# A change to a kernel

A Trainium2 kernel in raw Bass. Each change is traced through the code before it is run; then its result is given, and at the end why.

## The inputs

From the reference program:

~~~python
kernel_name = 'mk_flamingo_gated_d1_seqx_r4_0e3946'
~~~

The reference program's inputs, by name, type and shape:

~~~text
x: float32 [4, 512, 512]
ctx_2048: float32 [4, 512, 512]
g_xattn: float32 [1]
g_ffn: float32 [1]
L0_ffn_gate_w: float32 [16, 512]
L0_ffn_gate_b: float32 [16]
L0_ffn_w1: float32 [16, 352, 512]
L0_ffn_b1: float32 [16, 352]
L0_ffn_w2: float32 [16, 512, 352]
L0_ffn_b2: float32 [16, 512]
L0_ffn_w3: float32 [16, 352, 512]
L0_ffn_b3: float32 [16, 352]
L0_ffn_ws1: float32 [704, 512]
L0_ffn_bs1: float32 [704]
L0_ffn_ws2: float32 [512, 704]
L0_ffn_bs2: float32 [512]
L0_ffn_ws3: float32 [704, 512]
L0_ffn_bs3: float32 [704]
~~~

## The kernel

This version passes the check below. Parts that the changes do not touch are left out, as marked.

~~~python
from contextlib import ExitStack
import concourse.bass as bass
from concourse import mybir
F32 = mybir.dt.float32
F32R = mybir.dt.float32r
I32 = mybir.dt.int32
ALU = mybir.AluOpType
ACT = mybir.ActivationFunctionType
AX = mybir.AxisListType
P = 128
NB = 4
BT = 512
NT = BT // P
T = NB * BT
D = 512
KC = D // P
E = 16
TOP_K = 6
H = 352
HS = 704
HID = E * H + HS
CH = -(-HID // P)
W = 3 * D + 2
UNIT = 32
UPC = P // UNIT
UNITS = CH * UPC
UE = H // UNIT
STEPS = CH * NB
BODY = 2 * NB
LOOPS = (STEPS - 2) // BODY
FP8_MAX = 448.0
ACT_EPS = 1e-4
W_EPS = 1e-6
LN_EPS = 1e-5
EXP_MASK = 0x7F800000
FP8_LEAST = 2.0 ** -6
FP8_ROUND = 1.5 * 2.0 ** 20
ABSENT = -1e30
TAKEN = -3e38
T_USES = 2 * NT + 2
SC = 4
GCH = 7 + 2 * NT
X_USES = 2 * NT + 1
def build(nc, t):
    assert H % UNIT == 0 and HS % UNIT == 0 and CH % 2 == 0
    with ExitStack() as ctx:
        def sb(name, shape, dt=F32):
            return ctx.enter_context(nc.sbuf_tensor(name + "_sb", shape, dt))
        def sem(name):
            return ctx.enter_context(nc.semaphore(name))
        xT_hi = sb("xT_hi", [P, KC, T], F32R)
        xT_lo = sb("xT_lo", [P, KC, T], F32R)
# ... lines 53 to 70 left out
        ctx_v = sb("ctx_v", [P, KC * D])
# ... lines 72 to 74 left out
        ctx_s = sb("ctx_s", [P, 4, 16])
        xa = sb("xa", [P, NT, D])
        xm = sh
        xs = sb("xs", [P, 4, 16])
        a_hi, a_lo = h_hi, h_lo
        xb = sb("xb", [P, NT, D])
        stat = sb("stat", [P, 2, NT, 6])
        mv = sb("mv", [P, 2, NT, 2])
        rs = sb("rs", [P, 5, 2, NT])
# ... lines 84 to 90 left out
        cexp = nc.dram_tensor("cexp", [UNITS, T], F32).ap()
        bank = [ctx.enter_context(nc.psum_tensor(f"bank{i}", [P, 512], F32)) for i in range(8)]
        psA, psB, psY = bank[0:2], bank[2:4], bank[4:6]
        psT, psX = bank[6:8], bank[4:6]
        S = {}
        for n in ("gates_in", "x_in", "ctx_in", "set_up", "tanh_done", "gate_hi_done", "gate_lo_done",
                  "cmax", "call", "cscale", "cv", "cm", "cq", "chi", "clo",
                  "st1", "st2", "aggr", "powd", "rstd", "xn1", "xn2", "amax", "xsc", "xv", "xmg", "xq", "xdq",
                  "tp1", "tp2", "t_hi1", "t_hi2", "psT_free", "xmm", "psX_free", "gmm", "gtp", "gch", "gexp", "cwd",
                  "cwtp", "cstored", "bmm",
                  "w_in", "w_hi_done", "w_lo_done", "a_ready", "b_ready", "silu_done",
                  "sc_done", "h_done", "hi_done", "lo_done", "y_ready", "y_free", "stored"):
            S[n] = sem(n)
        SEED, SEEDED = 1, ("tp1", "tp2", "xmm", "gtp", "cwtp", "psT_free", "psX_free")
        c_in = [sem(f"c_in{b}") for b in range(NB)]
        block = ctx.enter_context(nc.Block())
        def val(k, o, per=1, extra=0):
            return k * (BODY * per) + (o * per + extra)
        @block.sync
        def _(sp):
            sp.sem_inc(S["cstored"], 16 * SEED)
            sp.dma_start(y[:, 0:NT, :], t["x"][0:BT].rearrange("(n p) d -> p n d", p=P)).then_inc(S["x_in"], 16)
            sp.dma_start(ctx_v[:].rearrange("p (c n) -> p c n", c=KC),
                         t["ctxT"][0].rearrange("(c p) n -> p c n", p=P)).then_inc(S["ctx_in"], 16)
            sp.dma_start(ident[:], t["ident"]).then_inc(S["gates_in"], 16)
            sp.dma_start(gate_raw[:], t["gate_wT"].rearrange("(c p) e -> p c e", p=P)).then_inc(S["gates_in"], 16)
            sp.dma_start(tanh_g[:, 0:1], t["g_xattn"].partition_broadcast(P)).then_inc(S["gates_in"], 16)
            sp.dma_start(tanh_g[:, 1:2], t["g_ffn"].partition_broadcast(P)).then_inc(S["gates_in"], 16)
            sp.dma_start(gate_bias[:], t["gate_b"].partition_broadcast(P)).then_inc(S["gates_in"], 16)
            sp.dma_start(bias_o[:], t["bias_o"]).then_inc(S["gates_in"], 16)
            sp.dma_start(w_raw[:], t["w_all"][0]).then_inc(S["w_in"], 16)
            x_t = t["x"].rearrange("(b n p) d -> b p n d", p=P, n=NT)
            ctx_t = t["ctxT"].rearrange("b (c p) n -> b p c n", p=P)
            ctx_dst = ctx_v[:].rearrange("p (c n) -> p c n", c=KC)
            def spread_c(b):
                sp.wait_ge(S["psT_free"], SEED + T_USES * (b + 1))
                cols = bass.ds(b * BT, BT)
                sp.dma_start(cexp[0:E * UE, cols].rearrange("(e u) n -> e u n", u=UE),
                             cwT[0:E, :].unsqueeze(1).broadcast_to([E, UE, BT])).then_inc(S["cstored"], 16)
                sp.dma_start(cexp[E * UE:UNITS, cols].rearrange("(e u) n -> e u n", e=1),
                             cwT[E:E + 1, :].unsqueeze(1).broadcast_to([1, UNITS - E * UE, BT])
                             ).then_inc(S["cstored"], 16)
            with sp.Fori(0, NB - 1) as b:
                sp.wait_ge(S["x_in"], 16 * (b + 1))
                sp.dma_start(y[:, bass.ds((b + 1) * NT, NT), :], x_t[bass.ds(b + 1, 1)].squeeze(0)
                             ).then_inc(S["x_in"], 16)
                sp.wait_ge(S["clo"], b + 1)
                sp.dma_start(ctx_dst, ctx_t[bass.ds(b + 1, 1)].squeeze(0)).then_inc(S["ctx_in"], 16)
                spread_c(b)
            spread_c(NB - 1)
            sp.wait_ge(S["cstored"], 16 * SEED + 32 * NB)
            def load_c(g, b):
                src = cexp[bass.ds(g * UPC, UPC), b * BT:(b + 1) * BT]
                sp.dma_start(c_bc[:, b, :], src.unsqueeze(1).broadcast_to([UPC, UNIT, BT])
                             ).then_inc(c_in[b], 16)
            for b in range(NB):
                load_c(0, b)
            def step(k, o):
                b, g = o % NB, k * 2 + o // NB
                sp.wait_ge(S["sc_done"], val(k, o, 1, 1))
                load_c(g + 1, b)
                if b == 2:
                    sp.wait_ge(S["w_lo_done"], g + 2)
                    sp.dma_start(w_raw[:], t["w_all"][bass.ds(g + 2, 1)].squeeze(0)).then_inc(S["w_in"], 16)
            sp.wait_ge(S["w_lo_done"], 1)
            sp.dma_start(w_raw[:], t["w_all"][1]).then_inc(S["w_in"], 16)
            step(0, 0)
            step(0, 1)
            with sp.Fori(0, LOOPS) as k:
                for o in range(2, BODY + 2):
                    step(k, o)
            for o in range(BODY * LOOPS + 2, STEPS - NB):
                sp.wait_ge(S["sc_done"], o + 1)
                load_c(o // NB + 1, o % NB)
            out_t = t["out"].rearrange("(b n p) d -> b p n d", p=P, n=NT)
            for b in range(NB):
                sp.wait_ge(S["y_free"], 2 + NT * (STEPS - NB + b + 1))
                sp.dma_start(out_t[b], y[:, b * NT:(b + 1) * NT, :]).then_inc(S["stored"], 16)
            sp.wait_ge(S["stored"], 16 * NB)
        def wait_apart(e, name, value):
            register = e.to_reg(value)
            e.wait_ge(S["set_up"], 5)
            e.wait_ge(S[name], register)
        def prep(e, name, b, n, per):
            e.wait_ge(S[name], b * per + n + (SEED if name in SEEDED else 0))
        def rounds(e, round_):
            round_(0, True, False)
            with e.Fori(1, NB) as r:
                round_(r, True, True)
            round_(NB, False, True)
        @block.gpsimd
        def _(pool):
            pool.memset(const_half[:], -0.5).then_inc(S["set_up"], 1)
            pool.memset(biased[:], ABSENT).then_inc(S["set_up"], 1)
            pool.memset(gate_hi[:].bitcast(F32), 0.0).then_inc(S["set_up"], 1)
            pool.memset(gate_lo[:].bitcast(F32), 0.0).then_inc(S["set_up"], 1)
            pool.memset(mv[:], 1.0).then_inc(S["set_up"], 1)
            pool.wait_ge(S["set_up"], 5)
            cv16 = ctx_v[:].rearrange("p (q n) -> p q n", n=P)
            def round_(r, first, second):
                wait_apart(pool, "aggr", r + 1)
                pool.tensor_scalar(rs[:, 0], mv[:, :, :, 1], LN_EPS, None, ALU.add).then_inc(S["powd"], 1)
                prep(pool, "powd", r, 1, 2)
                pool.tensor_tensor(rs[:, 1], rs[:, 0], const_half[:], ALU.pow).then_inc(S["powd"], 1)
                if not first:
                    return
                wait_apart(pool, "cmax", r + 1)
                pool.partition_all_reduce(ctx_s[:, 1, :], ctx_s[:, 0, :], P, bass.bass_isa.ReduceOp.max
                                          ).then_inc(S["call"], 1)
                prep(pool, "cscale", r, SC, SC)
                pool.tensor_tensor(cv16, cv16, ctx_s[:, 2, :].unsqueeze(2).broadcast_to([P, 16, P]), ALU.mult
                                   ).then_inc(S["cv"], 1)
                prep(pool, "xmg", r, 2, 2)
                for i in range(NT):
                    pool.tensor_tensor(xa[:, i, :], xa[:, i, :], xm[:, i, :], ALU.add).then_inc(S["xq"], 1)
                for i in range(NT):
                    prep(pool, "xq", r, i + 1, 2 * NT)
                    pool.tensor_tensor(xa[:, i, :], xa[:, i, :], xm[:, i, :], ALU.subtract).then_inc(S["xq"], 1)
                prep(pool, "cm", r, 2, 2)
                pool.tensor_tensor(ctx_v[:], ctx_v[:], ctx_m[:], ALU.add).then_inc(S["cq"], 1)
                prep(pool, "cq", r, 1, 3)
                pool.tensor_tensor(ctx_v[:], ctx_v[:], ctx_m[:], ALU.subtract).then_inc(S["cq"], 1)
                prep(pool, "cq", r, 2, 3)
                pool.tensor_tensor(cv16, cv16, ctx_s[:, 3, :].unsqueeze(2).broadcast_to([P, 16, P]), ALU.mult
                                   ).then_inc(S["cq"], 1)
            rounds(pool, round_)
            def split_lo(g, j):
                pool.wait_ge(S["w_hi_done"], 2 * g + 2)
                pool.tensor_tensor(w_lo[j][:], w_raw[:, 0:3 * D], w_hi[j][:].bitcast(F32), ALU.subtract
                                   ).then_inc(S["w_lo_done"], 1)
            def step(k, o, last=False):
                b, j = o % NB, o % 2
                pool.wait_ge(S["silu_done"], val(k, o, 1, 1))
                pool.wait_ge(c_in[b], (k * 2 + o // NB + 1) * 16)
                pool.tensor_tensor(silu[:, j, :], silu[:, j, :], c_bc[:, b, :], ALU.mult).then_inc(S["sc_done"], 1)
                if b == 2 and not last:
                    split_lo(k * 2 + o // NB + 1, (o // NB + 1) % 2)
            split_lo(0, 0)
            step(0, 0)
            step(0, 1)
            with pool.Fori(0, LOOPS) as k:
                for o in range(2, BODY + 2):
                    step(k, o)
            for o in range(BODY * LOOPS + 2, STEPS):
                step(0, o, last=o >= STEPS - NB)
        @block.scalar
        def _(act):
            def copy(out, in_):
                return nc.scalar.activation(out, in_, ACT.Copy)
            def split_hi(j):
                copy(bias_h[:, j, :], w_raw[:, 3 * D:W]).then_inc(S["w_hi_done"], 1)
                copy(w_hi[j][:], w_raw[:, 0:3 * D]).then_inc(S["w_hi_done"], 1)
            act.wait_ge(S["gates_in"], 16 * 6)
            nc.scalar.activation(tanh_g[:], tanh_g[:], ACT.Tanh).then_inc(S["tanh_done"], 1)
            act.wait_ge(S["set_up"], 5)
            copy(gate_hi[:, :, 0:E], gate_raw[:]).then_inc(S["gate_hi_done"], 1)
            act.wait_ge(S["w_in"], 16)
            split_hi(0)
            def round_(r, first, second):
                b = r - 1
                for i in range(NT if second else 0):
                    prep(act, "tp1", b, i + 1, NT)
                    act.wait_ge(S["xmm"], SEED + b * NT + max(i - 1, 0))
                    copy(a_hi[i % 2][:], psT[i % 2][:]).then_inc(S["t_hi1"], 1)
                prep(act, "rstd", r, 5, 5)
                for half, dst in ((1, xb), (0, xa)):
                    if not (second if half else first):
                        continue
                    act.wait_ge(S["tp2" if half else "tp1"], SEED + b * NT if half else SEED + r * NT)
                    for i in range(NT):
                        row = (b if half else r) * NT + i
                        nc.scalar.activation(dst[:, i, :], y[:, bass.ds(row, 1), :].squeeze(1), ACT.Identity,
                                             bias=rs[:, 4, half, i:i + 1], scale=rs[:, 3, half, i:i + 1]
                                             ).then_inc(S["xn2" if half else "xn1"], 1)
                if second:
                    for i in range(NT):
                        prep(act, "tp2", b, i + 1, NT)
                        copy(xT_hi[:, :, bass.ds(b * BT + i * P, P)],
                             psT[i % 2][:].rearrange("p (c n) -> p c n", c=KC)).then_inc(S["t_hi2"], 1)
                    prep(act, "gmm", b, 1, 1)
                    act.wait_ge(S["gtp"], SEED + b)
                    copy(score[:], psX[0][0:E, :]).then_inc(S["psX_free"], 1)
                    act.wait_ge(S["psT_free"], SEED + b * T_USES + 2 * NT + 1)
                    nc.scalar.activation(gt[:, 1], gt[:, 0], ACT.Exp).then_inc(S["gexp"], 1)
                if first:
                    for i in range(NT):
                        prep(act, "xq", r, NT + i + 1, 2 * NT)
                        for c in range(KC):
                            q = xa[:, i, c * P:(c + 1) * P]
                            nc.scalar.activation(q, q, ACT.Copy, scale=xs[:, 3, i * KC + c:i * KC + c + 1]
                                                 ).then_inc(S["xdq"], 1)
                if second:
                    prep(act, "cwtp", b, 1, 1)
                    act.wait_ge(S["cstored"], 16 * SEED + b * 32)
                    act.wait_ge(S["psX_free"], SEED + b * X_USES)
                    copy(cwT[:], psT[1][0:E + 1, :]).then_inc(S["psT_free"], 1)
                if first:
                    prep(act, "cq", r, 3, 3)
                    act.wait_ge(S["xmm"], SEED + r * NT)
                    copy(ctx_hi[:].rearrange("p c n -> p (c n)"), ctx_v[:]).then_inc(S["chi"], 1)
            rounds(act, round_)
            def step(k, o, last=False):
                b, j = o % NB, o % 2
                g = k * 2 + o // NB
                act.wait_ge(S["a_ready"], val(k, o, 1, 1))
                if o > 1:
                    act.wait_ge(S["h_done"], val(k, o, 1, -1))
                nc.scalar.activation(silu[:, j, :], psA[j][:], ACT.Silu, bias=bias_h[:, (o // NB) % 2, 0:1]
                                     ).then_inc(S["silu_done"], 1)
                if b == 1 and not last:
                    act.wait_ge(S["w_in"], g * 16 + 32)
                    if o > 1:
                        act.wait_ge(S["y_ready"], g * (NB * NT))
                    split_hi((o // NB + 1) % 2)
                act.wait_ge(S["h_done"], val(k, o, 1, 1))
                if o > 1:
                    act.wait_ge(S["y_ready"], val(k, o, NT, -NT))
                copy(h_hi[j][:], h32[:, j, :]).then_inc(S["hi_done"], 1)
            step(0, 0)
            step(0, 1)
# ... lines 311 to 316 left out
        def _(dve):
            V = nc.vector
# ... lines 319 to 325 left out
            V.tensor_copy(cw[:, :, E:E + 1], tanh_g[:, 1:2].unsqueeze(1).broadcast_to([P, NT, 1])
                          ).then_inc(S["gate_lo_done"], 1)
            def scales(s, name, b):
                prep(dve, name, b, 1, SC)
                V.reciprocal(s[:, 2, :], s[:, 1, :]).then_inc(S[name], 1)
                V.tensor_scalar(s[:, 3, :], s[:, 1, :], 1.0 / FP8_MAX, None, ALU.mult).then_inc(S[name], 1)
                prep(dve, name, b, 2, SC)
                V.tensor_scalar(s[:, 2, :], s[:, 2, :], FP8_MAX, None, ALU.mult).then_inc(S[name], 1)
                prep(dve, name, b, SC, SC)
            def magic(v, m, name, b):
                V.tensor_scalar(m[:].bitcast(I32), v[:].bitcast(I32), EXP_MASK, None, ALU.bitwise_and
                                ).then_inc(S[name], 1)
                prep(dve, name, b, 1, 2)
                V.tensor_scalar(m[:], m[:], FP8_LEAST, FP8_ROUND, ALU.max, ALU.mult).then_inc(S[name], 1)
            xa16 = xa[:].rearrange("p i (c n) -> p (i c) n", n=P)
            cv16 = ctx_v[:].rearrange("p (q n) -> p q n", n=P)
            def round_(r, first, second):
                b = r - 1
                def row(n, i):
                    return y[:, bass.ds(n * NT + i, 1), :].squeeze(1)
                def attention_lo(i):
                    prep(dve, "t_hi1", b, i + 1, NT)
                    dve.wait_ge(S["xmm"], SEED + b * NT + max(i - 1, 0))
                    V.tensor_tensor(a_lo[i % 2][:], psT[i % 2][:],
                                    a_hi[i % 2][:].bitcast(F32), ALU.subtract
                                    ).then_inc(S["psT_free"], 1)
                def residual(i):
                    prep(dve, "xmm", b, i + 1, NT)
                    V.scalar_tensor_tensor(row(b, i), psX[i % 2][:], tanh_g[:, 0:1], row(b, i), ALU.mult, ALU.add
                                           ).then_inc(S["psX_free"], 1)
                def ctx_maxima():
                    dve.wait_ge(S["ctx_in"], (r + 1) * 16)
                    V.tensor_reduce(ctx_s[:, 0, :], cv16, AX.X, ALU.max, apply_absolute_value=True
                                    ).then_inc(S["cmax"], 1)
                def x_statistics():
                    dve.wait_ge(S["x_in"], (r + 1) * 16)
                    for i in range(NT):
                        V.bn_stats(stat[:, 0, i, :], row(r, i)).then_inc(S["st1"], 1)
                if second:
                    attention_lo(0)
                    attention_lo(1)
                if first:
                    ctx_maxima()
                if second:
# ... lines 370 to 372 left out
                    attention_lo(3)
                    residual(2)
                if first:
                    x_statistics()
                if second:
                    residual(3)
                    for i in range(NT):
                        wait_apart(dve, "psX_free", SEED + b * X_USES + i + 1)
                        V.bn_stats(stat[:, 1, i, :], row(b, i)).then_inc(S["st2"], 1)
                for half, n in ((0, r), (1, b)):
                    if not (second if half else first):
                        continue
                    for i in range(NT):
                        wait_apart(dve, "st2" if half else "st1", n * NT + i + 1)
                        last = V.bn_aggr(mv[:, half, i, :], stat[:, half, i, :])
                last.then_inc(S["aggr"], 1)
                if first:
                    prep(dve, "call", r, 1, 1)
                    V.tensor_scalar(ctx_s[:, 1, :], ctx_s[:, 1, :], W_EPS, None, ALU.max).then_inc(S["cscale"], 1)
                    scales(ctx_s, "cscale", r)
                prep(dve, "powd", r, 2, 2)
                V.tensor_tensor(rs[:, 2], rs[:, 1], rs[:, 1], ALU.mult).then_inc(S["rstd"], 1)
                prep(dve, "rstd", r, 1, 5)
                V.tensor_tensor(rs[:, 2], rs[:, 2], rs[:, 0], ALU.mult).then_inc(S["rstd"], 1)
                prep(dve, "rstd", r, 2, 5)
                V.tensor_scalar(rs[:, 2], rs[:, 2], -0.5, 1.5, ALU.mult, ALU.add).then_inc(S["rstd"], 1)
                prep(dve, "rstd", r, 3, 5)
                V.tensor_tensor(rs[:, 3], rs[:, 1], rs[:, 2], ALU.mult).then_inc(S["rstd"], 1)
                prep(dve, "rstd", r, 4, 5)
                V.scalar_tensor_tensor(rs[:, 4], mv[:, :, :, 0], -1.0, rs[:, 3], ALU.mult, ALU.mult
                                       ).then_inc(S["rstd"], 1)
                def expert_lo(i):
                    prep(dve, "t_hi2", b, i + 1, NT)
                    cols = bass.ds(b * BT + i * P, P)
                    V.tensor_tensor(xT_lo[:, :, cols], psT[i % 2][:].rearrange("p (c n) -> p c n", c=KC),
                                    xT_hi[:, :, cols].bitcast(F32), ALU.subtract).then_inc(S["psT_free"], 1)
                if first:
                    prep(dve, "xn1", r, NT, NT)
                    V.tensor_reduce(xs[:, 0, :], xa16, AX.X, ALU.max, apply_absolute_value=True
                                    ).then_inc(S["amax"], 1)
                    prep(dve, "amax", r, 1, 1)
                    V.tensor_scalar(xs[:, 1, :], xs[:, 0, :], ACT_EPS, None, ALU.max).then_inc(S["xsc"], 1)
                    scales(xs, "xsc", r)
                if second:
                    expert_lo(0)
                    expert_lo(1)
                if first:
                    V.tensor_tensor(xa16, xa16, xs[:, 2, :].unsqueeze(2).broadcast_to([P, 16, P]), ALU.mult
                                    ).then_inc(S["xv"], 1)
                if second:
                    expert_lo(2)
                    expert_lo(3)
                if first:
                    prep(dve, "xv", r, 1, 1)
                    magic(xa, xm, "xmg", r)
                    prep(dve, "cv", r, 1, 1)
                    magic(ctx_v, ctx_m, "cm", r)
                if second:
                    routing(b)
                    for i in range(NT):
# ... lines 433 to 435 left out
                if first:
                    prep(dve, "chi", r, 1, 1)
                    V.tensor_tensor(ctx_lo[:].rearrange("p c n -> p (c n)"), ctx_v[:],
                                    ctx_hi[:].rearrange("p c n -> p (c n)").bitcast(F32), ALU.subtract
                                    ).then_inc(S["clo"], 1)
            def routing(b):
                prep(dve, "gtp", b, 1, 1)
                ps = psT[0][:, 0:NT * E].rearrange("p (i e) -> p i e", e=E)
                V.tensor_reduce(g1[:, 0, :], ps, AX.X, ALU.max).then_inc(S["gch"], 1)
                prep(dve, "gch", b, 1, GCH)
                V.tensor_tensor(gt[:, 0], ps, g1[:, 0, :].unsqueeze(2).broadcast_to([P, NT, E]), ALU.subtract
                                ).then_inc(S["psT_free"], 1)
                prep(dve, "gexp", b, 1, 1)
                V.tensor_reduce(g1[:, 1, :], gt[:, 1], AX.X, ALU.add).then_inc(S["gch"], 1)
                prep(dve, "gch", b, 2, GCH)
                V.reciprocal(g1[:, 2, :], g1[:, 1, :]).then_inc(S["gch"], 1)
# ... lines 452 to 455 left out
                V.tensor_tensor(biased[:, 0, :, 0:E], gt[:, 2], gate_bias[:].unsqueeze(1).broadcast_to([P, NT, E]),
                                ALU.add).then_inc(S["gch"], 1)
                wait_apart(dve, "gch", b * GCH + 5)
                for i in range(NT):
                    V.max(top8[:, i, :], biased[:, 0, i, 0:E]).then_inc(S["gch"], 1)
                prep(dve, "gch", b, 5 + NT, GCH)
                V.memset(top8[:, :, TOP_K:8], ABSENT).then_inc(S["gch"], 1)
# ... lines 463 to 469 left out
                prep(dve, "gch", b, 7 + 2 * NT, GCH)
                dve.wait_ge(S["cwtp"], SEED + b)
                V.tensor_scalar(cw[:, :, 0:E], gt[:, 0], tanh_g[:, 1:2], None, ALU.mult).then_inc(S["cwd"], 1)
            rounds(dve, round_)
            dve.wait_ge(S["psX_free"], SEED + X_USES * NB)
            dve.nop().then_inc(S["y_free"], 2)
            def add_out(k, o, i):
                dve.wait_ge(S["y_ready"], val(k, o, NT, -NT + i + 1))
                q = ((o - 1) % NB) * NT + i
                V.tensor_tensor(y[:, q, :], psY[i % 2][:], y[:, q, :], ALU.add).then_inc(S["y_free"], 1)
            def step(k, o):
                j = o % 2
# ... lines 482 to 488 left out
                V.scalar_tensor_tensor(h32[:, j, :], psB[j][:], bias_h[:, (o // NB) % 2, 1:2],
                                       silu[:, j, :], ALU.add, ALU.mult).then_inc(S["h_done"], 1)
                if o > 0:
                    add_out(k, o, 2)
# ... lines 493 to 507 left out
        def _(pe):
            def three(out, a_hi, a_lo, b_hi, b_lo, start, stop):
                nc.tensor.matmul(out, a_hi, b_hi, start=start, stop=False)
                nc.tensor.matmul(out, a_hi, b_lo, start=False, stop=False)
                return nc.tensor.matmul(out, a_lo, b_hi, start=False, stop=stop)
            pe.wait_ge(S["gates_in"], 16 * 6)
            pe.wait_ge(S["gate_lo_done"], 2)
            def round_(r, first, second):
                if not second:
                    return
                b = r - 1
                def t_free(n):
                    pe.wait_ge(S["psT_free"], SEED + b * T_USES + max(n - 1, 0))
                def x_free(n):
                    pe.wait_ge(S["psX_free"], SEED + b * X_USES + max(n - 1, 0))
                def transposes(i, src, name, per, signal, use):
                    prep(pe, name, b, per * (i + 1), per * NT)
                    t_free(use)
                    for c in range(KC):
                        last = nc.tensor.transpose(psT[i % 2][:, c * P:(c + 1) * P],
                                                   src[:, i, c * P:(c + 1) * P], ident[:])
                    last.then_inc(S[signal], 1)
                def attend(i):
                    prep(pe, "psT_free", b, i + 1, T_USES)
                    prep(pe, "clo", b, 1, 1)
                    x_free(i)
                    for c in range(KC):
                        last = three(psX[i % 2][:], a_hi[i % 2][:, c * P:(c + 1) * P], a_lo[i % 2][:, c * P:(c + 1) * P], ctx_hi[:, c, :],
                                     ctx_lo[:, c, :], c == 0, c == KC - 1)
                    last.then_inc(S["xmm"], 1)
                for i in range(NT):
                    transposes(i, xa, "xdq", KC, "tp1", i)
                    if i:
                        attend(i - 1)
                attend(NT - 1)
                for i in range(NT):
                    transposes(i, xb, "xn2", 1, "tp2", NT + i)
                pe.wait_ge(S["psT_free"], SEED + b * T_USES + 2 * NT)
                x_free(NT)
                cols = bass.ds(b * BT, BT)
                for c in range(KC):
                    last = three(psX[0][:], gate_hi[:, c, :], gate_lo[:, c, :], xT_hi[:, c, cols],
                                 xT_lo[:, c, cols], c == 0, c == KC - 1)
                last.then_inc(S["gmm"], 1)
                wait_apart(pe, "psX_free", SEED + b * X_USES + NT + 1)
                for i in range(NT):
                    last = nc.tensor.transpose(psT[0][:, i * E:(i + 1) * E], score[:, i * P:(i + 1) * P],
                                               ident[0:E, 0:E])
                last.then_inc(S["gtp"], 1)
                prep(pe, "cwd", b, 1, 1)
                for i in range(NT):
                    last = nc.tensor.transpose(psT[1][0:E + 1, i * P:(i + 1) * P], cw[:, i, :], ident[:])
                last.then_inc(S["cwtp"], 1)
                prep(pe, "psT_free", b, T_USES, T_USES)
                for i in range(NT):
                    x_free(NT + 1 + i)
                    nc.tensor.matmul(psX[(i + 1) % 2][:], cwT[:, i * P:(i + 1) * P], bias_o[:], start=True,
                                     stop=True).then_inc(S["bmm"], 1)
            rounds(pe, round_)
            def up(k, o, which):
                j, w, b = o % 2, (o // NB) % 2, o % NB
                out = (psA, psB)[which][j]
                if o > 1:
                    pe.wait_ge(S["h_done" if which else "silu_done"], val(k, o, 1, -1))
                for c in range(KC):
                    cols = slice(which * D + c * P, which * D + (c + 1) * P)
                    tok = slice(b * BT, (b + 1) * BT)
                    last = three(out[:], w_hi[w][:, cols], w_lo[w][:, cols], xT_hi[:, c, tok], xT_lo[:, c, tok],
                                 c == 0, c == KC - 1)
                last.then_inc(S["b_ready" if which else "a_ready"], 1)
            def down(k, o, i):
                j, w = (o - 1) % 2, ((o - 1) // NB) % 2
                pe.wait_ge(S["y_free"], val(k, o, NT, -NT + i + 1))
                tok = slice(i * P, (i + 1) * P)
                last = three(psY[i % 2][:], h_hi[j][:, tok], h_lo[j][:, tok], w_hi[w][:, 2 * D:3 * D],
                             w_lo[w][:, 2 * D:3 * D], True, True)
                return last
            def step(k, o):
                if o % NB == 0:
                    pe.wait_ge(S["w_lo_done"], k * 2 + o // NB + 1)
                up(k, o, 0)
                if o > 0:
                    pe.wait_ge(S["lo_done"], val(k, o))
                    down(k, o, 0).then_inc(S["y_ready"], 1)
                    down(k, o, 1).then_inc(S["y_ready"], 1)
                up(k, o, 1)
                if o > 0:
                    down(k, o, 2).then_inc(S["y_ready"], 1)
                    down(k, o, 3).then_inc(S["y_ready"], 1)
# ... lines 597 to 601 left out
            for o in range(BODY * LOOPS + 2, STEPS):
                step(0, o)
            pe.wait_ge(S["lo_done"], STEPS)
            for i in range(NT):
                down(0, STEPS, i).then_inc(S["y_ready"], 1)
_OUT = (NB, BT, D)
def kernel(x, ctx_2048, g_xattn, g_ffn, L0_ffn_gate_w, L0_ffn_gate_b, L0_ffn_w1, L0_ffn_b1, L0_ffn_w2, L0_ffn_b2,
# ... lines 609 to 612 left out
    def rows(experts, shared):
        a = np.concatenate([np.asarray(experts).reshape(E * H, -1), np.asarray(shared).reshape(HS, -1)])
        return np.concatenate([a, np.zeros((CH * P - HID, a.shape[1]), a.dtype)])
    def up(w):
        return w.reshape(CH, P, KC, P).transpose(0, 3, 2, 1).reshape(CH, P, D)
# ... lines 618 to 633 left out
    t = {n: nc.dram_tensor(n, a.shape, mybir.dt.from_np(a.dtype), kind="ExternalInput").ap()
         for n, a in arrays.items()}
    t["out"] = nc.dram_tensor("out", (T, D), F32, kind="ExternalOutput").ap()
# ... lines 637 to 640 left out
~~~

## The check

Each version is built for the chip and then run in the instruction-level simulator with its race detector on. The run must end, and the outputs must be finite and agree with the reference within bounds. A version can fail by a data race, a semaphore race, a deadlock, NaN or inf, wrong values, a read of memory that it has not written, or a refusal by the build. The simulator fills memory that was never written with NaN and refuses most reads of bytes that still belong to an earlier tile.

## Change 1, to the kernel above

~~~diff
--- before.py
+++ after.py
@@ -94,7 +94,7 @@
         psT, psX = bank[6:8], bank[4:6]
         S = {}
         for n in ("gates_in", "x_in", "ctx_in", "set_up", "tanh_done", "gate_hi_done", "gate_lo_done",
-                  "cmax", "call", "cscale", "cv", "cm", "cq", "chi", "clo",
+                  "cmax", "call", "cscale", "cv", "cm", "cq", "cdq", "chi", "clo",
                   "st1", "st2", "aggr", "powd", "rstd", "xn1", "xn2", "amax", "xsc", "xv", "xmg", "xq", "xdq",
                   "tp1", "tp2", "t_hi1", "t_hi2", "psT_free", "xmm", "psX_free", "gmm", "gtp", "gch", "gexp", "cwd",
                   "cwtp", "cstored", "bmm",
@@ -174,10 +174,11 @@
         def prep(e, name, b, n, per):
             e.wait_ge(S[name], b * per + n + (SEED if name in SEEDED else 0))
         def rounds(e, round_):
-            round_(0, True, False)
-            with e.Fori(1, NB) as r:
-                round_(r, True, True)
-            round_(NB, False, True)
+            round_(0, True, False, True)
+            with e.Fori(1, NB - 1) as r:
+                round_(r, True, True, True)
+            round_(NB - 1, True, True, False)
+            round_(NB, False, True, False)
         @block.gpsimd
         def _(pool):
             pool.memset(const_half[:], -0.5).then_inc(S["set_up"], 1)
@@ -186,33 +187,31 @@
             pool.memset(gate_lo[:].bitcast(F32), 0.0).then_inc(S["set_up"], 1)
             pool.memset(mv[:], 1.0).then_inc(S["set_up"], 1)
             pool.wait_ge(S["set_up"], 5)
-            cv16 = ctx_v[:].rearrange("p (q n) -> p q n", n=P)
-            def round_(r, first, second):
+            def power(r):
                 wait_apart(pool, "aggr", r + 1)
                 pool.tensor_scalar(rs[:, 0], mv[:, :, :, 1], LN_EPS, None, ALU.add).then_inc(S["powd"], 1)
                 prep(pool, "powd", r, 1, 2)
                 pool.tensor_tensor(rs[:, 1], rs[:, 0], const_half[:], ALU.pow).then_inc(S["powd"], 1)
+            def round_(r, first, second, after):
+                if first:
+                    wait_apart(pool, "cmax", r + 1)
+                    pool.partition_all_reduce(ctx_s[:, 1, :], ctx_s[:, 0, :], P, bass.bass_isa.ReduceOp.max
+                                              ).then_inc(S["call"], 1)
+                power(r + 1)
                 if not first:
                     return
-                wait_apart(pool, "cmax", r + 1)
-                pool.partition_all_reduce(ctx_s[:, 1, :], ctx_s[:, 0, :], P, bass.bass_isa.ReduceOp.max
-                                          ).then_inc(S["call"], 1)
-                prep(pool, "cscale", r, SC, SC)
-                pool.tensor_tensor(cv16, cv16, ctx_s[:, 2, :].unsqueeze(2).broadcast_to([P, 16, P]), ALU.mult
-                                   ).then_inc(S["cv"], 1)
                 prep(pool, "xmg", r, 2, 2)
-                for i in range(NT):
-                    pool.tensor_tensor(xa[:, i, :], xa[:, i, :], xm[:, i, :], ALU.add).then_inc(S["xq"], 1)
-                for i in range(NT):
-                    prep(pool, "xq", r, i + 1, 2 * NT)
-                    pool.tensor_tensor(xa[:, i, :], xa[:, i, :], xm[:, i, :], ALU.subtract).then_inc(S["xq"], 1)
+                for i in range(0, NT, 2):
+                    for k, op in ((0, ALU.add), (2, ALU.subtract)):
+                        for j in (i, i + 1):
+                            if k:
+                                prep(pool, "xq", r, 2 * i + j - i + 1, 2 * NT)
+                            pool.tensor_tensor(xa[:, j, :], xa[:, j, :], xm[:, j, :], op).then_inc(S["xq"], 1)
                 prep(pool, "cm", r, 2, 2)
                 pool.tensor_tensor(ctx_v[:], ctx_v[:], ctx_m[:], ALU.add).then_inc(S["cq"], 1)
-                prep(pool, "cq", r, 1, 3)
+                prep(pool, "cq", r, 1, 2)
                 pool.tensor_tensor(ctx_v[:], ctx_v[:], ctx_m[:], ALU.subtract).then_inc(S["cq"], 1)
-                prep(pool, "cq", r, 2, 3)
-                pool.tensor_tensor(cv16, cv16, ctx_s[:, 3, :].unsqueeze(2).broadcast_to([P, 16, P]), ALU.mult
-                                   ).then_inc(S["cq"], 1)
+            power(0)
             rounds(pool, round_)
             def split_lo(g, j):
                 pool.wait_ge(S["w_hi_done"], 2 * g + 2)
@@ -246,23 +245,35 @@
             copy(gate_hi[:, :, 0:E], gate_raw[:]).then_inc(S["gate_hi_done"], 1)
             act.wait_ge(S["w_in"], 16)
             split_hi(0)
-            def round_(r, first, second):
+            def blockwise(x, scale, q):
+                for c in q:
+                    v = x[:, c * P:(c + 1) * P]
+                    last = nc.scalar.activation(v, v, ACT.Copy, scale=scale[:, c:c + 1])
+                return last
+            xa_flat = xa[:].rearrange("p i d -> p (i d)")
+            def normalise(dst, n, half, i):
+                nc.scalar.activation(dst[:, i, :], y[:, bass.ds(n * NT + i, 1), :].squeeze(1), ACT.Identity,
+                                     bias=rs[:, 4, half, i:i + 1], scale=rs[:, 3, half, i:i + 1]
+                                     ).then_inc(S["xn2" if half else "xn1"], 1)
+            def round_(r, first, second, after):
                 b = r - 1
-                for i in range(NT if second else 0):
-                    prep(act, "tp1", b, i + 1, NT)
-                    act.wait_ge(S["xmm"], SEED + b * NT + max(i - 1, 0))
-                    copy(a_hi[i % 2][:], psT[i % 2][:]).then_inc(S["t_hi1"], 1)
-                prep(act, "rstd", r, 5, 5)
-                for half, dst in ((1, xb), (0, xa)):
-                    if not (second if half else first):
-                        continue
-                    act.wait_ge(S["tp2" if half else "tp1"], SEED + b * NT if half else SEED + r * NT)
+                if first:
+                    prep(act, "rstd", r, 5, 5)
+                for i in range(NT):
+                    if second:
+                        prep(act, "tp1", b, i + 1, NT)
+                        act.wait_ge(S["xmm"], SEED + b * NT + max(i - 1, 0))
+                        copy(a_hi[i % 2][:], psT[i % 2][:]).then_inc(S["t_hi1"], 1)
+                    if first:
+                        normalise(xa, r, 0, i)
+                if first:
+                    prep(act, "cscale", r, SC, SC)
+                    blockwise(ctx_v, ctx_s[:, 2, :], range(16)).then_inc(S["cv"], 1)
+                if second:
+                    prep(act, "rstd", r + 1, 5, 5)
+                    act.wait_ge(S["tp2"], SEED + b * NT)
                     for i in range(NT):
-                        row = (b if half else r) * NT + i
-                        nc.scalar.activation(dst[:, i, :], y[:, bass.ds(row, 1), :].squeeze(1), ACT.Identity,
-                                             bias=rs[:, 4, half, i:i + 1], scale=rs[:, 3, half, i:i + 1]
-                                             ).then_inc(S["xn2" if half else "xn1"], 1)
-                if second:
+                        normalise(xb, b, 1, i)
                     for i in range(NT):
                         prep(act, "tp2", b, i + 1, NT)
                         copy(xT_hi[:, :, bass.ds(b * BT + i * P, P)],
@@ -274,18 +285,17 @@
                     nc.scalar.activation(gt[:, 1], gt[:, 0], ACT.Exp).then_inc(S["gexp"], 1)
                 if first:
                     for i in range(NT):
-                        prep(act, "xq", r, NT + i + 1, 2 * NT)
-                        for c in range(KC):
-                            q = xa[:, i, c * P:(c + 1) * P]
-                            nc.scalar.activation(q, q, ACT.Copy, scale=xs[:, 3, i * KC + c:i * KC + c + 1]
-                                                 ).then_inc(S["xdq"], 1)
+                        prep(act, "xq", r, 4 * (i // 2) + 3 + i % 2, 2 * NT)
+                        blockwise(xa_flat, xs[:, 3, :], range(i * KC, (i + 1) * KC)).then_inc(S["xdq"], 1)
                 if second:
                     prep(act, "cwtp", b, 1, 1)
                     act.wait_ge(S["cstored"], 16 * SEED + b * 32)
                     act.wait_ge(S["psX_free"], SEED + b * X_USES)
                     copy(cwT[:], psT[1][0:E + 1, :]).then_inc(S["psT_free"], 1)
                 if first:
-                    prep(act, "cq", r, 3, 3)
+                    prep(act, "cq", r, 2, 2)
+                    blockwise(ctx_v, ctx_s[:, 3, :], range(16)).then_inc(S["cdq"], 1)
+                    prep(act, "cdq", r, 1, 1)
                     act.wait_ge(S["xmm"], SEED + r * NT)
                     copy(ctx_hi[:].rearrange("p c n -> p (c n)"), ctx_v[:]).then_inc(S["chi"], 1)
             rounds(act, round_)
@@ -339,10 +349,32 @@
                 V.tensor_scalar(m[:], m[:], FP8_LEAST, FP8_ROUND, ALU.max, ALU.mult).then_inc(S[name], 1)
             xa16 = xa[:].rearrange("p i (c n) -> p (i c) n", n=P)
             cv16 = ctx_v[:].rearrange("p (q n) -> p q n", n=P)
-            def round_(r, first, second):
+            def row(n, i):
+                return y[:, bass.ds(n * NT + i, 1), :].squeeze(1)
+            def x_statistics(n):
+                dve.wait_ge(S["x_in"], (n + 1) * 16)
+                for i in range(NT):
+                    V.bn_stats(stat[:, 0, i, :], row(n, i)).then_inc(S["st1"], 1)
+            def aggregate(r, first, second):
+                for half, n in ((0, r), (1, r - 2)):
+                    for i in range(NT if (second if half else first) else 0):
+                        wait_apart(dve, "st2" if half else "st1", n * NT + i + 1)
+                        last = V.bn_aggr(mv[:, half, i, :], stat[:, half, i, :])
+                last.then_inc(S["aggr"], 1)
+            def deviation(r):
+                prep(dve, "powd", r, 2, 2)
+                V.tensor_tensor(rs[:, 2], rs[:, 1], rs[:, 1], ALU.mult).then_inc(S["rstd"], 1)
+                prep(dve, "rstd", r, 1, 5)
+                V.tensor_tensor(rs[:, 2], rs[:, 2], rs[:, 0], ALU.mult).then_inc(S["rstd"], 1)
+                prep(dve, "rstd", r, 2, 5)
+                V.tensor_scalar(rs[:, 2], rs[:, 2], -0.5, 1.5, ALU.mult, ALU.add).then_inc(S["rstd"], 1)
+                prep(dve, "rstd", r, 3, 5)
+                V.tensor_tensor(rs[:, 3], rs[:, 1], rs[:, 2], ALU.mult).then_inc(S["rstd"], 1)
+                prep(dve, "rstd", r, 4, 5)
+                V.scalar_tensor_tensor(rs[:, 4], mv[:, :, :, 0], -1.0, rs[:, 3], ALU.mult, ALU.mult
+                                       ).then_inc(S["rstd"], 1)
+            def round_(r, first, second, after):
                 b = r - 1
-                def row(n, i):
-                    return y[:, bass.ds(n * NT + i, 1), :].squeeze(1)
                 def attention_lo(i):
                     prep(dve, "t_hi1", b, i + 1, NT)
                     dve.wait_ge(S["xmm"], SEED + b * NT + max(i - 1, 0))
@@ -357,10 +389,6 @@
                     dve.wait_ge(S["ctx_in"], (r + 1) * 16)
                     V.tensor_reduce(ctx_s[:, 0, :], cv16, AX.X, ALU.max, apply_absolute_value=True
                                     ).then_inc(S["cmax"], 1)
-                def x_statistics():
-                    dve.wait_ge(S["x_in"], (r + 1) * 16)
-                    for i in range(NT):
-                        V.bn_stats(stat[:, 0, i, :], row(r, i)).then_inc(S["st1"], 1)
                 if second:
                     attention_lo(0)
                     attention_lo(1)
@@ -373,39 +401,17 @@
                     attention_lo(3)
                     residual(2)
                 if first:
-                    x_statistics()
+                    prep(dve, "call", r, 1, 1)
+                    V.tensor_scalar(ctx_s[:, 1, :], ctx_s[:, 1, :], W_EPS, None, ALU.max).then_inc(S["cscale"], 1)
+                    scales(ctx_s, "cscale", r)
+                if after:
+                    x_statistics(r + 1)
                 if second:
                     residual(3)
                     for i in range(NT):
                         wait_apart(dve, "psX_free", SEED + b * X_USES + i + 1)
                         V.bn_stats(stat[:, 1, i, :], row(b, i)).then_inc(S["st2"], 1)
-                for half, n in ((0, r), (1, b)):
-                    if not (second if half else first):
-                        continue
-                    for i in range(NT):
-                        wait_apart(dve, "st2" if half else "st1", n * NT + i + 1)
-                        last = V.bn_aggr(mv[:, half, i, :], stat[:, half, i, :])
-                last.then_inc(S["aggr"], 1)
-                if first:
-                    prep(dve, "call", r, 1, 1)
-                    V.tensor_scalar(ctx_s[:, 1, :], ctx_s[:, 1, :], W_EPS, None, ALU.max).then_inc(S["cscale"], 1)
-                    scales(ctx_s, "cscale", r)
-                prep(dve, "powd", r, 2, 2)
-                V.tensor_tensor(rs[:, 2], rs[:, 1], rs[:, 1], ALU.mult).then_inc(S["rstd"], 1)
-                prep(dve, "rstd", r, 1, 5)
-                V.tensor_tensor(rs[:, 2], rs[:, 2], rs[:, 0], ALU.mult).then_inc(S["rstd"], 1)
-                prep(dve, "rstd", r, 2, 5)
-                V.tensor_scalar(rs[:, 2], rs[:, 2], -0.5, 1.5, ALU.mult, ALU.add).then_inc(S["rstd"], 1)
-                prep(dve, "rstd", r, 3, 5)
-                V.tensor_tensor(rs[:, 3], rs[:, 1], rs[:, 2], ALU.mult).then_inc(S["rstd"], 1)
-                prep(dve, "rstd", r, 4, 5)
-                V.scalar_tensor_tensor(rs[:, 4], mv[:, :, :, 0], -1.0, rs[:, 3], ALU.mult, ALU.mult
-                                       ).then_inc(S["rstd"], 1)
-                def expert_lo(i):
-                    prep(dve, "t_hi2", b, i + 1, NT)
-                    cols = bass.ds(b * BT + i * P, P)
-                    V.tensor_tensor(xT_lo[:, :, cols], psT[i % 2][:].rearrange("p (c n) -> p c n", c=KC),
-                                    xT_hi[:, :, cols].bitcast(F32), ALU.subtract).then_inc(S["psT_free"], 1)
+                aggregate(r + 1, after, second)
                 if first:
                     prep(dve, "xn1", r, NT, NT)
                     V.tensor_reduce(xs[:, 0, :], xa16, AX.X, ALU.max, apply_absolute_value=True
@@ -413,18 +419,21 @@
                     prep(dve, "amax", r, 1, 1)
                     V.tensor_scalar(xs[:, 1, :], xs[:, 0, :], ACT_EPS, None, ALU.max).then_inc(S["xsc"], 1)
                     scales(xs, "xsc", r)
-                if second:
-                    expert_lo(0)
-                    expert_lo(1)
+                deviation(r + 1)
                 if first:
                     V.tensor_tensor(xa16, xa16, xs[:, 2, :].unsqueeze(2).broadcast_to([P, 16, P]), ALU.mult
                                     ).then_inc(S["xv"], 1)
-                if second:
-                    expert_lo(2)
-                    expert_lo(3)
-                if first:
                     prep(dve, "xv", r, 1, 1)
                     magic(xa, xm, "xmg", r)
+                def expert_lo(i):
+                    prep(dve, "t_hi2", b, i + 1, NT)
+                    cols = bass.ds(b * BT + i * P, P)
+                    V.tensor_tensor(xT_lo[:, :, cols], psT[i % 2][:].rearrange("p (c n) -> p c n", c=KC),
+                                    xT_hi[:, :, cols].bitcast(F32), ALU.subtract).then_inc(S["psT_free"], 1)
+                if second:
+                    for i in range(NT):
+                        expert_lo(i)
+                if first:
                     prep(dve, "cv", r, 1, 1)
                     magic(ctx_v, ctx_m, "cm", r)
                 if second:
@@ -470,6 +479,9 @@
                 prep(dve, "gch", b, 7 + 2 * NT, GCH)
                 dve.wait_ge(S["cwtp"], SEED + b)
                 V.tensor_scalar(cw[:, :, 0:E], gt[:, 0], tanh_g[:, 1:2], None, ALU.mult).then_inc(S["cwd"], 1)
+            x_statistics(0)
+            aggregate(0, True, False)
+            deviation(0)
             rounds(dve, round_)
             dve.wait_ge(S["psX_free"], SEED + X_USES * NB)
             dve.nop().then_inc(S["y_free"], 2)
@@ -512,7 +524,7 @@
                 return nc.tensor.matmul(out, a_lo, b_hi, start=False, stop=stop)
             pe.wait_ge(S["gates_in"], 16 * 6)
             pe.wait_ge(S["gate_lo_done"], 2)
-            def round_(r, first, second):
+            def round_(r, first, second, after):
                 if not second:
                     return
                 b = r - 1
@@ -520,8 +532,8 @@
                     pe.wait_ge(S["psT_free"], SEED + b * T_USES + max(n - 1, 0))
                 def x_free(n):
                     pe.wait_ge(S["psX_free"], SEED + b * X_USES + max(n - 1, 0))
-                def transposes(i, src, name, per, signal, use):
-                    prep(pe, name, b, per * (i + 1), per * NT)
+                def transposes(i, src, name, signal, use):
+                    prep(pe, name, b, i + 1, NT)
                     t_free(use)
                     for c in range(KC):
                         last = nc.tensor.transpose(psT[i % 2][:, c * P:(c + 1) * P],
@@ -536,12 +548,12 @@
                                      ctx_lo[:, c, :], c == 0, c == KC - 1)
                     last.then_inc(S["xmm"], 1)
                 for i in range(NT):
-                    transposes(i, xa, "xdq", KC, "tp1", i)
+                    transposes(i, xa, "xdq", "tp1", i)
                     if i:
                         attend(i - 1)
                 attend(NT - 1)
                 for i in range(NT):
-                    transposes(i, xb, "xn2", 1, "tp2", NT + i)
+                    transposes(i, xb, "xn2", "tp2", NT + i)
                 pe.wait_ge(S["psT_free"], SEED + b * T_USES + 2 * NT)
                 x_free(NT)
                 cols = bass.ds(b * BT, BT)
~~~

### Trace

**1. The diff, hunk by hunk.**
- Semaphore list: adds `cdq`.
- `rounds`: passes a fourth argument, the flag `after`; trips are r=0, Fori 1..NB-2, then NB-1=3, then NB=4.
- Pool: `power` moved ahead by one round; both `cv16` scalings leave Pool; `xq` is done in pairs; `cq` goes from 3 to 2 per round.
- Act: `blockwise` scales `ctx_v` by `ctx_s[:, 2]` (signals `cv`) and by `ctx_s[:, 3]` (signals `cdq`); `normalise` into `xa` is interleaved with the `a_hi` copies; `xdq` is one per i.
- DVE: `x_statistics`, `aggregate`, `deviation` hoisted. Round r takes statistics of block r+1, aggregates and computes `rs` for round r+1; a prologue does index 0. `expert_lo` moves after `magic(xa...)`.
- PE: `transposes` waits for i+1 of NT instead of per*(i+1).
- No hunk touches `@block.sync`.

**2. The Pool `xq` counts.** For i=0 the adds bring `xq` to 1 and 2; the subtracts wait `2*i + j - i + 1` = 1 and 2 and bring 3 and 4. For i=2 the adds bring 5 and 6; the subtracts wait 4+2-2+1=5 and 6 and bring 7 and 8. Act waits `4 * (i // 2) + 3 + i % 2` = 3, 4, 7, 8. Each is the subtract of its own row. The counts agree with 2*NT=8 per round.

**3. `cv`, `cq`, `cdq`.** Could Act scale `ctx_v` before its scale exists? `prep(act, "cscale", r, SC, SC)` asks for all four increments: one clamp, two from the reciprocal and 1/448 product, one from the last multiply. DVE's `magic(ctx_v, ...)` waits `cv` r+1; the increment sits on the last of 16 activations, and ScalarE is strict FIFO. Pool adds after `cm` 2 and subtracts after `cq` 1; Act waits `cq` 2, then `cdq` 1 before the `ctx_hi` copy. Each link has its wait. In-place `v, v` with a `[P,1]` pointer scale in SBUF is a legal ScalarE operand form.

**4. `rs` and `mv` reuse.** `deviation(r + 1)` overwrites `rs[:, 3]` and `rs[:, 4]`, which `normalise(xa, r, 0, i)` reads in round r. DVE passes `prep(dve, "xn1", r, NT, NT)` first, so those four reads have completed. The half-1 reads by `normalise(xb, b, 1, i)` lie before `xn2`, `tp2` and `t_hi2`, which `expert_lo` waits for before the next round's deviation. `aggregate(r+1)` rewrites `mv` after DVE waited `powd` in `deviation(r)`, so Pool's read is over. The Pool memset of `mv` is covered by the `set_up` 5 wait in `wait_apart`.

**5. Number of aggregates.** The prologue gives `aggr`=1 and rounds 0..4 bring it to 6. `power(0)` waits 1; `power(r + 1)` waits r+2, the last being 6. For `aggregate(4, False, True)` in round 3, half 1 uses n=4-2=2=b. The indices hold.

**6. Round 0, for liveness.** The prologue's `x_statistics(0)` waits `x_in` 16, given by SP's first DMA. Then `aggr` 1, `powd` 2, `rstd` 5. In round 0 DVE signals `cmax`, waits `call` 1 (Pool reduces before `power(1)`), produces `cscale` 4, then `x_statistics(1)` waits `x_in` 32. SP's Fori at b=0 waits `x_in` 16 and issues block 1 at once, so 32 arrives. `aggr` 2 follows, then `xn1` 4, `powd` 4, `rstd` 10, `xv`, `xmg`, `cv`, `cm`, `chi`, `clo` 1. Act normalises `xa` with only `rstd` 5. Round 0 finishes.

**7. SP against the new look-ahead.** The x load now has to be one block earlier; is it? SP's loop body in order for trip b:
- `sp.wait_ge(S["x_in"], 16 * (b + 1))`, then the DMA of block b+1 into `y`;
- `sp.wait_ge(S["clo"], b + 1)`, then the context DMA;
- `spread_c(b)`, whose first line is `sp.wait_ge(S["psT_free"], SEED + T_USES * (b + 1))`.

Trip 0: `x_in` reaches 32, `clo` 1 is met, `ctx_in` reaches 32. SP then waits for `psT_free` >= 1 + 10 = 11. Block 2 of x is issued only in trip 1, behind that wait.

**8. DVE in round r=1.** With b=0 it does `attention_lo(0)`, `attention_lo(1)`, `ctx_maxima` (`ctx_in` 32, met), then the partly left-out lines, `attention_lo(3)`, `residual(2)`, then `call` 2 and the scales. Since `after` is true, `x_statistics(2)` executes `dve.wait_ge(S["x_in"], (n + 1) * 16)` = 48. Only blocks 0 and 1 have been issued, so `x_in` stands at 32.

**9. Can `psT_free` reach 11 without DVE passing that wait?** T_USES=2*NT+2=10: four from `attention_lo`, four from `expert_lo`, one from the `gt` subtraction in `routing`, and one from Act's `cwT` copy. Before `x_statistics(2)` DVE has supplied at most the four of `attention_lo`, giving 1+4=5. `expert_lo` and `routing(0)` stand later in DVE's stream. Act's copy needs `cwtp`, which needs PE after `cwd` from `routing`. No other printed line increments `psT_free`. The count stays at 5, short of 11.

So DVE waits on SP's block-2 load and SP waits on DVE's `expert_lo` and `routing`. In the earlier version DVE at r=1 asked for `x_in` 32, already issued, so the same SP order was enough. The left-out lines 370 to 372 lie in DVE's round and cannot issue x block 2, since SP's whole block is printed and is the only place incrementing `x_in`.

**10. The remaining places.** In round 1 Act overwrites `xa` row i after `tp1` i+1, when PE has read that row. PE's `xdq` wait of i+1 matches one increment per i, NT per round. `expert_lo` placed after `magic(xa)` makes no cycle of its own: `xn1` of round r is signalled before Act needs `tp2`. `power(r+1)` in Pool precedes `xmg`, and DVE signals `aggr` before `xn1`, so that order is live too.

**11. Weighing.** Nothing in round 0 shows a race or an unwritten read. The cycle in round 1 does not depend on timing: `x_in` >= 48 on VectorE and `psT_free` >= 11 on SP each need the other. The forecast is a hang in round 1 on every schedule.

Verdict before the run: it deadlocks (chance of passing: 3 in 100).

### Result

The version deadlocked.

~~~text
DeadlockException: Deadlock detected!
simulate(): machine quiescent with 6 timeline(s) still parked — deadlock:
  Core 0: ACT waits for DVE, DVE waits for SP, SP waits for ACT.
  The program has branches, so an instruction said to be still to come may never run.
  Core 0: ACT is stuck at I-640 (EventSemaphore, just before kernel.py:255): rstd (Sem120) is 10 and must be >= 15. DVE I-1378 (TensorTensor, kernel.py:366) would add 1, but comes 46 instructions after I-3488, where DVE is stuck; 14 more instructions would add to it.
  Core 0: DVE is stuck at I-3488 (FusedRegOps, just before kernel.py:357): x_in (Sem101) is 32 and must be >= 48. SP I-84 (DMACopy, kernel.py:135) adds 16 on each pass of its loop, and SP is stuck in that loop at I-3434.
  Core 0: SP is stuck at I-3434 (FusedRegOps, just before kernel.py:128): psT_free (Sem133) is 5 and must be >= 11. ACT I-751 (Activation, kernel.py:238) would add 1, but comes 43 instructions after I-640, where ACT is stuck; 29 more instructions would add to it.
  Core 0: PE is stuck at I-2231 (EventSemaphore, just before kernel.py:539): xn2 (Sem122) is 0 and must be >= 1. ACT I-647 (Activation, kernel.py:255) would add 1, but comes 2 instructions after I-640, where ACT is stuck; 11 more instructions would add to it.
  Core 0: PL is stuck at I-290 (TensorScalarPtr, kernel.py:192): aggr (Sem118) is 2 and must be >= 3. DVE I-1362 (BNStatsAggregate, kernel.py:362) would add 1, but comes 39 instructions after I-3488, where DVE is stuck; 2 more instructions would add to it.
~~~

## Trying a fix

Steps 7 to 9 found this: DVE at `x_in` 32 of 48 and SP at `psT_free` 5 of 11 are their two waits. ACT's `rstd`, PE's `xn2` and Pool's `aggr` waits follow from DVE. Repair must issue x block r+1 before SP's wait on round r.

~~~diff
--- before.py
+++ after.py
@@ -131,8 +131,8 @@
                              cwT[E:E + 1, :].unsqueeze(1).broadcast_to([1, UNITS - E * UE, BT])
                              ).then_inc(S["cstored"], 16)
+            for n in range(1, NB):
+                sp.wait_ge(S["x_in"], 16 * n)
+                sp.dma_start(y[:, n * NT:(n + 1) * NT, :], x_t[n]).then_inc(S["x_in"], 16)
             with sp.Fori(0, NB - 1) as b:
-                sp.wait_ge(S["x_in"], 16 * (b + 1))
-                sp.dma_start(y[:, bass.ds((b + 1) * NT, NT), :], x_t[bass.ds(b + 1, 1)].squeeze(0)
-                             ).then_inc(S["x_in"], 16)
                 sp.wait_ge(S["clo"], b + 1)
                 sp.dma_start(ctx_dst, ctx_t[bass.ds(b + 1, 1)].squeeze(0)).then_inc(S["ctx_in"], 16)
~~~

The three remaining x loads now wait only for the preceding x load, so `x_in` reaches 64 without any compute engine. Each increment is still ordered after the count that DVE waits for, and the loads fill disjoint blocks of `y`. Context loads keep their `clo` order, with `ctx_in` 48 issued in trip 1 as before. The remaining risk is a later fault in rounds 1 to 4, or a left-out alias of `y`; neither looks likely. Chance of passing: 88 in 100.

The patched version passed the check.

The run confirms that the loop over `n` breaks the cycle and that rounds 1 to 4 and the later phases pass with the rest of change 1 in place; the patched version was not run on a chip. The patch cures the fault and keeps the look-ahead. It gives up the old pacing: the context load of block 1 now also stands behind the wait for `x_in` 48. Issuing x block b+2 before `spread_c(b)` should also serve, with block 1 issued ahead of the loop and no x load in the last trip (not run). The pass also speaks against the alias of `y` that the forecast allowed for in left-out lines.

## Why change 1 failed

A wait cannot be met when its increment is queued behind a wait that needs it; this rule comes from the order of the code. In the previous kernel `x_statistics` served block r inside round r, and SP had issued that load before the `spread_c` wait on that round. The Trainium skill's page on debugging hangs names unsatisfiable waits as a cause of hangs, so a chip would be expected to hang too (not run).

The trace in hindsight. The forecast was right, and by the real cause. Steps 7 to 9 decided it, and the reported counts are the ones they derived. Step 5's `aggr` count and step 6's `rstd` 10 hold as well. Step 9's count rests partly on left-out lines, since the call `attention_lo(2)` and the seeding of `psT_free` are not printed; the reported value settles the total. The order doubts closed in steps 2 to 4 and 10 are settled only for the simulator, by the pass of the patched version.

To carry over. When a consumer is moved one round ahead, recount its wait against the loop that issues the load, and check that the load is not queued behind a wait needing the consumer's own later work.
